# A change to a kernel

A Trainium2 kernel in raw Bass. Each change is traced through the code before it is run; then its result is given, and at the end why.

## The inputs

From the reference program:

~~~python
kernel_name = 'mk_vit_tower_cls_d4_tok_img768_r4_22caa5'
~~~

The reference program's inputs, by name, type and shape:

~~~text
x: float32 [64, 3, 84, 84]
cls_tok: float32 [1, 1, 192]
L0_tok_conv_w: float32 [192, 3, 16, 16]
L0_tok_conv_b: float32 [192]
L0_tok_pos_table: float32 [1024, 192]
L0_attn_qA: float32 [192, 48]
L0_attn_qB: float32 [48, 192]
L0_attn_kA: float32 [192, 48]
L0_attn_kB: float32 [48, 192]
L0_attn_vA: float32 [192, 48]
L0_attn_vB: float32 [48, 192]
L0_attn_o_w: float32 [192, 192]
L0_ffn_gate_w: float32 [192, 32]
L0_ffn_gate_b: float32 [32]
L0_ffn_w1: float32 [32, 192, 768]
L0_ffn_b1: float32 [32, 768]
L0_ffn_w2: float32 [32, 768, 192]
L0_ffn_b2: float32 [32, 192]
L1_attn_qkv_w: float32 [2304, 192]
L1_attn_proj_w: float32 [192, 768]
L1_attn_proj_b: float32 [192]
L1_attn_tab_kv: float32 [30, 64]
L1_attn_tab_kh: float32 [30, 64]
L1_attn_tab_vv: float32 [30, 64]
L1_attn_tab_vh: float32 [30, 64]
L1_ffn_Wg: float32 [192, 8]
L1_ffn_W1: float32 [8, 192, 768]
L1_ffn_b1: float32 [8, 768]
L1_ffn_W2: float32 [8, 768, 192]
L1_ffn_b2: float32 [8, 192]
L2_attn_qkv_w: float32 [576, 192]
L2_attn_proj_w: float32 [192, 192]
L2_attn_proj_b: float32 [192]
L2_attn_rand_matrix: float32 [12, 16, 32]
L2_ffn_ln1_g: float32 [192]
L2_ffn_ln1_b: float32 [192]
L2_ffn_in_w: float32 [576, 192]
L2_ffn_in_b: float32 [576]
L2_ffn_out_w: float32 [192, 192]
L2_ffn_out_b: float32 [192]
L2_ffn_mlp_w1: float32 [192, 768]
L2_ffn_mlp_b1: float32 [768]
L2_ffn_mlp_w2: float32 [768, 192]
L2_ffn_mlp_b2: float32 [192]
L2_ffn_ln2_g: float32 [192]
L2_ffn_ln2_b: float32 [192]
L2_ffn_gate_w: float32 [4, 192]
L2_ffn_gate_b: float32 [4]
L2_ffn_exp_w1: float32 [4, 192, 768]
L2_ffn_exp_b1: float32 [4, 768]
L2_ffn_exp_w2: float32 [4, 768, 192]
L2_ffn_exp_b2: float32 [4, 192]
L3_attn_Wq: float32 [192, 192]
L3_attn_bq: float32 [192]
L3_attn_Wk: float32 [192, 192]
L3_attn_bk: float32 [192]
L3_attn_Wv: float32 [192, 192]
L3_attn_bv: float32 [192]
L3_attn_Wo: float32 [192, 192]
L3_attn_bo: float32 [192]
L3_ffn_g1: float32 [192]
L3_ffn_b1: float32 [192]
L3_ffn_g2: float32 [192]
L3_ffn_b2: float32 [192]
L3_ffn_Wr: float32 [192]
L3_ffn_br: float32 []
L3_ffn_Wq: float32 [192, 192]
L3_ffn_bq: float32 [192]
L3_ffn_Wk: float32 [192, 192]
L3_ffn_bk: float32 [192]
L3_ffn_Wv: float32 [192, 192]
L3_ffn_bv: float32 [192]
L3_ffn_Wo: float32 [192, 192]
L3_ffn_bo: float32 [192]
L3_ffn_Wm: float32 [192, 192]
L3_ffn_bm: float32 [192]
L3_ffn_W1: float32 [192, 768]
L3_ffn_bf1: float32 [768]
L3_ffn_W2: float32 [768, 192]
L3_ffn_bf2: float32 [192]
~~~

## The kernel

This version passes the check below. Parts that the changes do not touch are left out, as marked.

~~~python
import numpy as np
import concourse.bass as bass
from concourse import mybir
from contextlib import ExitStack
F32 = mybir.dt.float32
F32R = mybir.dt.float32r
I32 = mybir.dt.int32
ALU = mybir.AluOpType
ACT = mybir.ActivationFunctionType
AX = mybir.AxisListType
D = 192
DA = 128
# ... lines 13 to 16 left out
TILES = TOK // 128
HID = 768
HC = HID // 128
PIX = 768
BLOCKS = [(0, 3), (3, 3), (6, 3), (9, 4)]
RAW = 2 * HID + HC * D
# ... lines 23 to 28 left out
        self.sem, self.at = sem, at
# ... lines 30 to 39 left out
        self.at, self.n = {}, 0
        for name, width in spec:
            self.at[name] = (self.n, width)
            self.n += width
    def __getitem__(self, name):
        a, w = self.at[name]
        return slice(a, a + w)
    def lo(self, name):
        return self.at[name][0]
SHAPE_COLS = Columns([("ident", 128), ("head16", 6), ("head32", 3), ("head64", 2), ("cos", SLOT), ("sin", SLOT),
                      ("causal", SLOT), ("halfnorm", D), ("rowcol", 10), ("outside", 1), ("order8", 8)])
DATA_COLS = Columns([("L0_b1", 32 * HC), ("L1_b1", 8 * HC), ("L2m_b1", HC), ("L2e_b1", 4 * HC), ("L3_b1", HC),
                     ("L2f_qb", 2), ("L2f_kb", 2), ("L3a_qb", 2), ("L3a_kb", 2), ("L3f_qb", 2), ("L3f_kb", 2),
                     ("L2f_vb", 2), ("L3a_vb", 2), ("L3f_vb", 2),
                     ("L1_ob", 2), ("L2a_ob", 2), ("L2f_ob", 2), ("L3a_ob", 2), ("L3f_ob", 2),
                     ("ln_L2f1", 4), ("ln_L2f2", 4), ("ln_L3f1", 4), ("ln_L3f2", 4),
                     ("L0_g", 64), ("L1_g", 16), ("L2_g", 8), ("L3_r", 4),
                     ("L0_b2", D), ("L1_b2", D), ("L2e_b2", D),
                     ("rand", 2 * D), ("tabk", 40), ("tabv", 64)])
ROW_COLS = Columns([("ones", 128), ("L0_gb", 32), ("L1_gb", 8), ("L2_gb", 4),
                    ("L3_br", 2), ("L2m_b2", D), ("L3_b2", D),
                    ("L3_bo", D), ("L3_bm", D)])
def vit_tower(nc, a, out, stop=99):
    ctx = ExitStack()
    def sb(name, shape, dt=F32, scope=None):
        return (scope or ctx).enter_context(nc.sbuf_tensor(name, shape, dt))
    def pb(name):
        return ctx.enter_context(nc.psum_tensor(name, [128, 512], F32))
    signals = {}
    def signal(name, start=START):
        signals[name] = Signal(ctx.enter_context(nc.semaphore(name)), start)
        return signals[name]
    with ctx:
        h_tok = sb("h_tok", [128, TILES, D])
        y_tok = sb("y_tok", [128, TILES, D])
        n_tok = sb("n_tok", [128, TILES, D])
        feat = sb("feat", [128, 2, TOK])
        XP = TOK + 8
        xa_hi = sb("xa_hi", [128, XP], F32R)
        xa_lo = sb("xa_lo", [128, XP], F32R)
        xb = sb("xb", [128, XP], F32R)
        shp = sb("shp", [128, SHAPE_COLS.n])
        dat = sb("dat", [128, DATA_COLS.n])
        row = sb("row", [1, ROW_COLS.n])
        gate = sb("gate", [128, TILES, 32])
        gate_t = feat[0:32, 1, :]
        gsc = feat[:, 0, :].rearrange("p (k n) -> p k n", k=4)
        stats = sb("stats", [128, TILES, 6])
        mv = sb("mv", [128, TILES, 2])
        rstd = sb("rstd", [128, 4, TILES])
# ... lines 90 to 102 stand in the diff
        pix = sb("pix", [128, PIX // 128, TOK], scope=cv)
        conv_w = sb("conv_w", [128, PIX // 128, D], scope=cv)
# ... lines 105 to 111 stand in the diff
        sb("wp_narrow_low", [128, NARROW], F32R, nr)
        spare_low = sb("spare_low", [128, AW - NARROW], scope=nr)
        nr.close()
        at = ExitStack()
        wp_hi = sb("wp_hi", [128, AW], F32R, at)
        wp_lo = sb("wp_lo", [128, AW], F32R, at)
        xs = sb("xs", [128, 3, 2, 128], F32R, at)
        o_hi = sb("o_hi", [128, 6 * 208], F32R, at)
        o_lo = sb("o_lo", [128, 6 * 208], F32R, at)
        rw = ExitStack()
        wp_raw = sb("wp_raw", [128, AW], scope=rw)
        low = sb("low", [48, 3 * 256 + 5 * D], scope=rw)
        rw.close()
        q_t = sb("q_t", [128, 4 * 424], scope=at)
        k_t = sb("k_t", [128, 4, 416], scope=at)
        k_x = sb("k_x", [128, 12 * 416], scope=at)
        v_x = sb("v_x", [128, 2 * 1536 + 128], scope=at)
        z_t = [sb(f"z_t{j}", [128, 12, SLOT], scope=at) for j in range(2)]
        p_t = [sb(f"p_t{j}", [128, 12, 32], scope=at) for j in range(2)]
        p_x = [sb(f"p_x{j}", [128, 12, 32], scope=at) for j in range(2)]
        o_f = sb("o_f", [128, 2 * 6 * 208], scope=at)
        m12 = sb("m12", [128, 4, 12], scope=at)
        rel = [sb(f"rel{j}", [128, 12, 20], scope=at) for j in range(2)]
        bits = sb("bits", [128, 12, SLOT], scope=at)
        rel_u = sb("rel_u", [128, 2, 12, 5], scope=at)
        rel_a = sb("rel_a", [128, 12, 32], scope=at)
        at.close()
        bank = [pb(f"bank{j}") for j in range(8)]
        pix_in = [ctx.enter_context(nc.semaphore(f"pix_in{c}")) for c in range(PIX // 128)]
        names = ["consts_in", "conv_in", "phase_done", "dve_step", "act_step", "pool_step",
                 "w_in0", "w_in1", "w_split", "h_full", "h_act", "h_split", "y_full", "y_used", "att_in",
                 "job_full", "job_used", "staged", "bd_zero", "bd_full", "qk_ready", "s_full", "s_used", "z_full", "p_full",
                 "px_full", "av_full", "av_used", "t_full", "t_used", "out_done", "bridge", "k_done",
                 "o_split", "it_dve", "holds", "root", "normed", "hi_full", "scale_full", "lo_full", "hi_step", "rel_table", "att_hi", "att_ready"]
        s = {n: signal(n) for n in names}
        s["consts_in"].at = s["w_in0"].at = s["w_in1"].at = s["att_in"].at = s["out_done"].at = s["bridge"].at = 0
        s["phase_done"].at = s["conv_in"].at = 0
        phases = []
        def base(**adds):
            b = {k: signals[k].at for k in adds}
            for k, v in adds.items():
                signals[k].at += v
            return b
        def hold(eng):
            eng.sem_inc(s["holds"].sem, 1)
        def chain(eng, sig, n):
            def link(ins):
# ... lines 159 to 162 left out
        def beside(phase, *others):
            def in_turn(parts):
                def run_parts(eng):
                    for part in parts:
                        part(eng)
                return run_parts
            all_of = (phase,) + others
            return {kind: in_turn([ph[kind] for ph in all_of if kind in ph]) for kind in
                    ("sync", "tensor", "scalar", "vector", "gpsimd") if any(kind in ph for ph in all_of)}
# ... lines 172 to 176 left out
        def conv_phase():
# ... lines 178 to 195 left out
                    pe.wait_ge(s["job_used"].sem, b["job_used"] + t - 7)
# ... lines 197 to 199 left out
            def vector(dve):
                dve.wait_ge(s["consts_in"].sem, 16 * CONSTS)
                for t in range(TILES):
                    dve.wait_ge(s["job_full"].sem, b["job_full"] + t + 1)
                    nc.vector.tensor_tensor(h_tok[:, t, :], bank[t % 8][:, 0:D], tok0[:, t, :],
                                            ALU.add).then_inc(s["job_used"].sem, 1)
            phases.append(dict(tensor=tensor, vector=vector))
        def norm_phase(src, dst, *others):
# ... lines 208 to 234 left out
            phases.append(beside(dict(vector=vector, scalar=scalar), *others))
# ... lines 236 to 240 left out
        def features_phase(src, *others, ln=None, norm_of=None):
            b = base(t_full=4, t_used=4, dve_step=2 * TILES + 4, root=4, normed=4, hi_full=4, scale_full=4, lo_full=4, hi_step=8 if ln else 0)
# ... lines 243 to 245 left out
            def tensor(pe):
                for i, (t0, n) in enumerate(TBLK):
                    if norm_of is not None:
# ... lines 249 to 255 left out
            def scalar(act):
# ... lines 257 to 261 left out
                def normalise(i):
                    t0, n = TBLK[i]
                    act.wait_ge(s["scale_full"].sem, b["scale_full"] + i + 1)
                    for t in range(t0, t0 + n):
                        ins = nc.scalar.activation(src[:, t, :], norm_of[:, t, :], ACT.Identity,
                                                   bias=rstd[:, 3, t:t + 1], scale=rstd[:, 2, t:t + 1])
                    ins.then_inc(s["normed"].sem, 1)
                def high(i):
                    t0, n = TBLK[i]
                    act.wait_ge(s["t_full"].sem, b["t_full"] + i + 1)
                    for part in range(2):
                        src_p = banks(i, n)[part]
                        c = slice(128 * t0, 128 * (t0 + n))
                        for o in ((feat[:, part, c],) if ln else ((xa_hi, xb)[part][:, c],)):
                            if ln:
                                g = DATA_COLS.lo(ln) + part
# ... lines 278 to 282 left out
                if norm_of is not None:
# ... lines 284 to 286 left out
                    normalise(0)
                    root(2)
                    normalise(1)
                    root(3)
                    high(0)
                    normalise(2)
                    normalise(3)
# ... lines 294 to 297 left out
            def vector(dve):
                def statistics(i):
                    t0, n = TBLK[i]
                    first = b["dve_step"] + 2 * t0 + i
                    for t in range(t0, t0 + n):
                        nc.vector.bn_stats(stats[:, t, :], norm_of[:, t, :]).then_inc(s["dve_step"].sem, 1)
# ... lines 304 to 318 left out
                if norm_of is not None:
# ... lines 320 to 327 left out
                for i, (t0, n) in enumerate(TBLK):
# ... lines 329 to 331 left out
                    va, vb = (feat[:, 0, c], feat[64:128, 1, c]) if ln else (pa, pbk[64:128, :])
                    if ln:
# ... lines 334 to 339 left out
            if norm_of is None:
                for name in ("dve_step", "root", "normed", "scale_full", "t_used"):
                    signals[name].at = b[name]
            phases.append(beside(dict(tensor=tensor, scalar=scalar, vector=vector), *others))
# ... lines 344 to 349 left out
        def gates(E, g_col, gb_col, kind):
# ... lines 351 to 364 left out
                pe.wait_ge(s["job_used"].sem, b["job_used"] + 4)
# ... lines 366 to 387 left out
                        .then_inc(s["job_used"].sem, 1)
# ... lines 389 to 404 left out
                dve.wait_ge(s["job_full"].sem, b["job_full"] + 5)
                lg = bank[0][:, 0:TILES * E].rearrange("p (t e) -> p t e", e=E)
                link(nc.vector.tensor_copy(v3(3), lg))
                mx = sml[:, 0:TILES]
                def first_of(eq_src, target, dst):
                    order = shp[:, SHAPE_COLS["order8"]][:, 0:E].unsqueeze(1).to_broadcast(n3)
                    link(nc.vector.tensor_tensor(dst, eq_src, bc(target.unsqueeze(2), n3), ALU.is_equal))
                    link(nc.vector.tensor_tensor(dst, dst, order, ALU.mult))
                    link(nc.vector.tensor_reduce(sml[:, 48:48 + TILES], dst, AX.X, ALU.max))
                    link(nc.vector.tensor_tensor(dst, dst, bc(sml[:, 48:48 + TILES].unsqueeze(2), n3),
                                                 ALU.is_equal))
                link(nc.vector.tensor_reduce(mx, v3(3), AX.X, ALU.max))
                if kind != "top2":
                    link(nc.vector.tensor_tensor(v3(0), v3(3), bc(mx.unsqueeze(2), n3), ALU.subtract))
                    dve.wait_ge(s["act_step"].sem, b["act_step"] + 1)
                    link(nc.vector.tensor_reduce(sml[:, 16:16 + TILES], v3(1), AX.X, ALU.add))
                    link(nc.vector.reciprocal(sml[:, 32:32 + TILES], sml[:, 16:16 + TILES]))
                    inv = bc(sml[:, 32:32 + TILES].unsqueeze(2), n3)
                    if kind == "softmax":
                        link(nc.vector.tensor_tensor(G, v3(1), inv, ALU.mult))
                    else:
                        first_of(v3(3), mx, v3(2))
                        link(nc.vector.tensor_tensor(G, v3(2), inv, ALU.mult))
                else:
                    m2 = sml[:, 64:64 + TILES]
                    first_of(v3(3), mx, v3(2))
                    link(nc.vector.tensor_scalar(v3(1), v3(2), -BIG, None, ALU.mult))
                    link(nc.vector.tensor_tensor(v3(1), v3(1), v3(3), ALU.add))
                    link(nc.vector.tensor_reduce(m2, v3(1), AX.X, ALU.max))
                    link(nc.vector.tensor_copy(v3(3), v3(1)))
                    first = gsc[:, 0, 256:256 + TILES * E].rearrange("p (t e) -> p t e", e=E)
                    link(nc.vector.tensor_copy(first, v3(2)))
                    link(nc.vector.tensor_tensor(gsc[:, 0, 0:TILES], m2, mx, ALU.subtract))
                    dve.wait_ge(s["act_step"].sem, b["act_step"] + 1)
                    e2 = gsc[:, 1, 0:TILES]
                    link(nc.vector.tensor_scalar(sml[:, 16:16 + TILES], e2, 1.0, None, ALU.add))
                    link(nc.vector.reciprocal(sml[:, 32:32 + TILES], sml[:, 16:16 + TILES]))
                    link(nc.vector.tensor_tensor(sml[:, 80:80 + TILES], e2, sml[:, 32:32 + TILES], ALU.mult))
                    first_of(v3(3), m2, v3(2))
                    link(nc.vector.tensor_tensor(v3(2), v3(2), bc(sml[:, 80:80 + TILES].unsqueeze(2), n3),
                                                 ALU.mult))
                    link(nc.vector.tensor_tensor(first, first, bc(sml[:, 32:32 + TILES].unsqueeze(2), n3),
                                                 ALU.mult))
                    link(nc.vector.tensor_tensor(G, first, v3(2), ALU.add))
                assert n[0] == b["dve_step"] + steps
                dve.sem_inc(s["job_full"].sem, 1)
            return dict(tensor=(logits, turn), scalar=(exponents, keep_turned), vector=vector)
# ... lines 452 to 458 stand in the diff
                split_weights(pool, b, 0, 0, 0)
            return dict(sync=sync), dict(gpsimd=gpsimd), b
        def split_weights(pool, b, e, j, i, before_low=None):
            w_in, at = ((s["w_in0"], b["w_in0"]), (s["w_in1"], b["w_in1"]))[j]
            pool.wait_ge(w_in.sem, at + 16 * (i + 1))
            hold(pool)
            r1 = raw[j][:, 0:2 * HID].rearrange("p (k n) -> p k n", k=2)
            r2 = raw[j][:, 2 * HID:RAW].rearrange("p (c n) -> p c n", c=HC)
            nc.gpsimd.tensor_copy(w1_hi[j][:, :, :], r1).then_inc(s["w_split"].sem, 1)
            nc.gpsimd.tensor_copy(w2[j][:, :, 0:D], r2).then_inc(s["w_split"].sem, 1)
            if before_low:
                before_low()
            pool.wait_ge(s["w_split"].sem, b["w_split"] + 4 * e + 1)
            nc.gpsimd.tensor_tensor(w1_lo[j][:, :, :], r1, w1_hi[j][:, :, :].bitcast(F32),
                                    ALU.subtract).then_inc(s["w_split"].sem, 1)
            pool.wait_ge(s["w_split"].sem, b["w_split"] + 4 * e + 2)
            nc.gpsimd.tensor_tensor(w2[j][:, :, D:2 * D], r2, w2[j][:, :, 0:D].bitcast(F32),
                                    ALU.subtract).then_inc(s["w_split"].sem, 1)
        def experts_phase(E, dram, b1_col, b2_col, res, func, weights, gating=None):
            b = base(h_full=24 * E, h_act=24 * E, h_split=24 * E, y_full=TILES * (E + 1),
                     y_used=TILES * (E + 1), dve_step=(24 + TILES) * E)
            b.update(weights)
            w_in = [s["w_in0"], s["w_in1"]]
            STEPS = 24 + TILES
            def is_first(e):
                return isinstance(e, int) and e == 0
            def over_experts(eng, body, first=0):
                body(0, 0, 0)
                if E > 1:
                    body(1, 1, 0)
                    with eng.Fori(0, E // 2 - 1) as i:
                        body(2 * i + 2, 0, i + 1)
                        body(2 * i + 3, 1, i + 1)
            def sync(sp):
                if E > 2:
                    with sp.Fori(0, E // 2 - 1) as i:
                        for j in range(2):
                            sp.wait_ge(s["w_split"].sem, b["w_split"] + 4 * (2 * i + j + 1))
                            sp.dma_start(raw[j][:, :], dram[bass.ds(2 * i + j + 2, 1)]
                                         .rearrange("o p n -> p (o n)")).then_inc(w_in[j].sem, 16)
            def gpsimd(pool):
                def next_weights(e, j, i):
                    pool.wait_ge(s["h_split"].sem, b["h_split"] + 24 * e + 12)
                    def before_low():
                        pool.wait_ge(s["h_split"].sem, b["h_split"] + 24 * e + 24)
                        hold(pool)
                    split_weights(pool, b, e + 1, j, i, before_low)
# ... lines 506 to 510 left out
            def tensor(pe):
# ... lines 512 to 525 left out
                def up(e, j, k):
                    t0, nt = BLOCKS[k]
                    c = slice(128 * t0, 128 * (t0 + nt))
                    for m in range(HC):
# ... lines 530 to 536 left out
                def down(e, j, k):
                    t0, nt = BLOCKS[k]
                    for t in range(nt):
# ... lines 540 to 545 left out
                        for m in range(HC):
                            nc.tensor.matmul(o[:, 0:2 * D], hid_hi[k % 2][:, m, c], w2[j][:, m, :],
                                             start=m == 0, stop=False)
                            ins = nc.tensor.matmul(o[:, 0:D], hid_lo[k % 2][:, m, c], w2[j][:, m, 0:D],
                                                   start=False, stop=m == HC - 1)
# ... lines 551 to 561 left out
            def scalar(act):
# ... lines 563 to 565 left out
                def body(e, j, i):
                    for k, (t0, nt) in enumerate(BLOCKS):
                        for m in range(HC):
# ... lines 569 to 573 left out
                            bias = dat[:, col:col + 1] if E == 1 else dat[:, bass.ds(HC * e + col, 1)]
# ... lines 575 to 580 left out
            def vector(dve):
                if gating:
                    gating["vector"](dve)
                def add_second_biases():
                    for t in range(TILES):
                        dve.wait_ge(s["y_full"].sem, b["y_full"] + t + 1)
                        nc.vector.tensor_tensor(res[:, t, :], bank[t % 4][:, 0:D], res[:, t, :],
                                                ALU.add).then_inc(s["y_used"].sem, 1)
                def split(e, j, k):
# ... lines 590 to 595 left out
                    for m in range(HC):
# ... lines 597 to 599 left out
                        nc.vector.tensor_copy(hid_hi[k % 2][:, m, 0:w], h).then_inc(s["dve_step"].sem, 1)
                        dve.wait_ge(s["dve_step"].sem, b["dve_step"] + STEPS * e + 6 * k + m + 1
                                    + (BLOCKS[k - 1][0] if k > 1 else 0))
                        nc.vector.tensor_tensor(hid_lo[k % 2][:, m, 0:w], h,
                                                hid_hi[k % 2][:, m, 0:w].bitcast(F32),
                                                ALU.subtract).then_inc(s["h_split"].sem, 1)
                def gather(e, j, k):
                    t0, nt = BLOCKS[k]
                    for t in range(t0, t0 + nt):
# ... lines 609 to 612 left out
                        nc.vector.scalar_tensor_tensor(res[:, t, :], o[:, 0:D], g, res[:, t, :], ALU.mult,
# ... lines 614 to 616 left out
                        nc.vector.scalar_tensor_tensor(res[:, t, :], o[:, D:2 * D], g, res[:, t, :], ALU.mult,
                                                       ALU.add).then_inc(s["y_used"].sem, 1)
                def body(e, j, i):
                    split(e, j, 0)
                    if is_first(e):
                        add_second_biases()
                    for k in range(1, 4):
                        split(e, j, k)
# ... lines 625 to 627 left out
            phases.append(dict(tensor=tensor, scalar=scalar, vector=vector, gpsimd=gpsimd, sync=sync))
        def quantise_phase(x):
            b = base(dve_step=10, t_full=1, job_full=1)
            v = x[:, :, :].rearrange("p t d -> p (t d)")
            q = y_tok[:, :, :].rearrange("p t d -> p (t d)")
# ... lines 633 to 656 left out
            phases.append(dict(tensor=tensor, vector=vector))
        def route_phase():
# ... lines 659 to 670 left out
            def sync(sp):
                sp.wait_ge(s["phase_done"].sem, 3 * ROUTE[0])
                sp.dma_start(k_x[0:IMG, 1800:1800 + SLOT * SLOT], a["earlier"]).then_inc(s["bridge"].sem, 16)
                sp.wait_ge(s["job_used"].sem, b["job_used"] + 4)
                sp.dma_start(turn_d[0:1, :], s_row).then_inc(s["bridge"].sem, 16)
                sp.wait_ge(s["bridge"].sem, b["bridge"] + 32)
                sp.dma_start(s26, by_image(0)).then_inc(s["bridge"].sem, 16)
                sp.wait_ge(s["dve_step"].sem, b["dve_step"] + 9)
                sp.dma_start(by_image(1), w26).then_inc(s["bridge"].sem, 16)
                sp.dma_start(by_image(2), m26).then_inc(s["bridge"].sem, 16)
                sp.wait_ge(s["bridge"].sem, b["bridge"] + 80)
                sp.dma_start(w_row, turn_d[1:2, :]).then_inc(s["bridge"].sem, 16)
                sp.dma_start(m_row, turn_d[2:3, :]).then_inc(s["bridge"].sem, 16)
# ... lines 684 to 693 left out
                    pe.wait_ge(s["job_used"].sem, b["job_used"] + (4 if x < 4 else x + 1))
# ... lines 695 to 702 left out
                        .then_inc(s["job_used"].sem, 1)
# ... lines 704 to 737 left out
                            "p (c m t) -> p c m t", c=2, t=SLOT), AX.X, ALU.add).then_inc(s["job_used"].sem, 1)
                        dve.wait_ge(s["job_used"].sem, b["job_used"] + 4 + x + 1)
# ... lines 740 to 746 left out
                        t.then_inc(s["job_used"].sem, 1)
                        dve.wait_ge(s["job_used"].sem, b["job_used"] + 4 + x + 1)
# ... lines 749 to 754 left out
                            .then_inc(s["job_used"].sem, 1)
                        dve.wait_ge(s["job_used"].sem, b["job_used"] + 4 + x + 1)
# ... lines 757 to 762 left out
            phases.append(dict(tensor=tensor, scalar=scalar, vector=vector, sync=sync))
        mask_b = spare_low[:, 0:TOK]
        mask_row = wp_hi[0:1, MIXED_END:MIXED_END + TOK]
        bias_hi, bias_lo = (wp_hi[0:1, MIXED_END + TOK + D * j:MIXED_END + TOK + D * j + D] for j in range(2))
        ROUTE = [0]
        def add_phase(dst, src):
            def vector(dve):
                nc.vector.tensor_tensor(dst[:, :, :], dst[:, :, :], src[:, :, :], ALU.add)
            phases.append(dict(vector=vector))
        def attention_weights(cfg, after):
            cols = 2 * cfg.C + (cfg.no + (2 if cfg.mix else 0)) * D
            low_rank = cfg.low_rank
            b = base(att_in=32 if low_rank else 16, att_hi=1, att_ready=1, pool_step=1, lo_full=0, job_full=10 if low_rank else 0,
                     job_used=10 if low_rank else 0)
            n, QW = 4 * cfg.G * SLOT, 4 * cfg.G * SLOT + 8
            pads = [xs[:, p, :, :].rearrange("p j (m s) -> p (j m) s", s=32)[:, :, SLOT:32] for p in range(3)] + [p[:, :, SLOT:32] for p in p_t] + [v_x[:, :]]
            pads += [q_t[:, 0:cfg.no_q * QW].rearrange("p (c n) -> p c n", n=QW)[:, :, n:QW], rel_a[:, :, 20:32]]
            def sync(sp):
                sp.wait_ge(s["phase_done"].sem, 3 * after)
                if low_rank:
                    sp.dma_start(low[:, :], a[cfg.dram + "_low"]).then_inc(s["att_in"].sem, 16)
                    sp.dma_start(wp_raw[:, 2 * cfg.C:cols], a[cfg.dram]).then_inc(s["att_in"].sem, 16)
                else:
                    sp.dma_start(wp_raw[:, 0:cols], a[cfg.dram]).then_inc(s["att_in"].sem, 16)
            def tensor(pe):
                if not low_rank:
                    return
                pe.wait_ge(s["att_in"].sem, b["att_in"] + 32)
                pe.wait_ge(s["lo_full"].sem, b["lo_full"] + 4)
                for m in range(5):
                    f = (0, 0, 1, 1, 2)[m]
                    for k in range(2):
                        n = 2 * m + k
                        if n >= 4:
                            pe.wait_ge(s["job_used"].sem, b["job_used"] + n - 3)
                        nc.tensor.matmul(bank[n % 4][:, 0:D], low[:, 256 * f + 128 * k:256 * f + 128 * k + 128],
                                         low[:, 768 + D * m:768 + D * m + D], start=True, stop=True)\
                            .then_inc(s["job_full"].sem, 1)
            def scalar(act):
                for m in range(5 if low_rank else 0):
                    for k in range(2):
                        n = 2 * m + k
                        act.wait_ge(s["job_full"].sem, b["job_full"] + n + 1)
                        c = k * cfg.C + D * m
                        nc.scalar.activation(wp_raw[:, c:c + D], bank[n % 4][:, 0:D], ACT.Identity)\
                            .then_inc(s["job_used"].sem, 1)
                act.wait_ge(s["att_in"].sem, b["att_in"] + (32 if low_rank else 16))
                if low_rank:
                    act.wait_ge(s["job_used"].sem, b["job_used"] + 10)
                nc.scalar.activation(wp_hi[:, 0:cols], wp_raw[:, 0:cols], ACT.Identity)\
                    .then_inc(s["att_hi"].sem, 1)
            def gpsimd(pool):
                for m in pads[:-2] + pads[-1:]:
                    nc.gpsimd.memset(m.bitcast(F32) if m.dtype == F32R else m, 0.0)
                pool.wait_ge(s["att_hi"].sem, b["att_hi"] + 1)
                nc.gpsimd.tensor_tensor(wp_lo[:, 0:cols], wp_raw[:, 0:cols], wp_hi[:, 0:cols].bitcast(F32),
                                        ALU.subtract).then_inc(s["pool_step"].sem, 1)
# ... lines 820 to 826 stand in the diff
            W = H * d
            halves = 2 if W > 512 else 1
            HH, WH = H // halves, W // halves
            qk = cfg.qk
            qk_order = sorted(range(len(qk)), key=lambda y: qk[y][0][0] != "k")
            rel_kind = cfg.kind == "rel"
            kq = {"causal": [("qk", 0, 1)], "performer": [("fk", 0, 1)]}.get(cfg.kind, [("k", 0, 1), ("q", 0, 1)])
            if G == 4:
                order = [("qk", 0, 1)] if cfg.kind == "performer" else []
                order += [("exp", 2, 0), ("bd", 1, 0), ("values", 0, 0), ("v", 2, 0), ("scores", 3, 0)] + kq
# ... lines 837 to 853 stand in the diff
            half = len(qk) // 2
            projected = {"qk": qk_order, "k": qk_order[:half], "q": qk_order[half:]}
            jobs = []
            for name, i, g in turns(order):
                if name in projected:
                    jobs += [("qk", i, y) for y in projected[name]]
                elif name in ("fq", "fk"):
                    jobs += [(name, i, c) for c in range(4)]
                elif name == "v":
                    jobs += [("v", G * i + g, v) for v in range(halves)]
                elif name == "scores" and rel_kind:
                    jobs.append(("rel", G * i + g, 0))
                elif name == "mass":
                    jobs.append(("mass", G * i + g, 0))
                elif name == "out":
                    jobs += [("out", i, 0), ("out", i, 1)]
            at = {job: y for y, job in enumerate(jobs)}
            last_qk = ("fq", 3) if cfg.kind == "performer" else ("qk", qk_order[-1])
            def added_back(i, g):
                first, end = n * i // 128, n * (i + 1) // 128
                middle = first + 2 if G == 4 else end
                return range(first, middle) if g == 0 else range(middle, end)
            av_banks, back_banks = ((0, 1), (2, 3)) if G == 4 else ((0, 1, 2), (3,))
            NA, NB = len(av_banks), len(back_banks)
            C = cfg.dve_steps
            b = base(job_full=len(jobs), job_used=len(jobs), staged=3 * 16, bd_zero=1, bd_full=16, k_done=NI, s_full=16,
                     s_used=16, z_full=16, p_full=16, px_full=16, av_full=16 * halves, av_used=16 * halves,
                     o_split=NI, it_dve=C * NI, qk_ready=2 * NI, rel_table=5 * rel_kind, t_full=TILES, t_used=TILES)
            s_free, s_free_at = (s["z_full"], b["z_full"]) if cfg.kind == "softmax" else (s["s_used"], b["s_used"])
            heads = shp[0:R, SHAPE_COLS[{16: "head16", 32: "head32", 64: "head64"}[cfg.R // HCH]]]
            def w_part(w, k, c0, m):
                return w[:, k * cfg.C + c0:k * cfg.C + c0 + m]
            def w_pair(w, c0, m):
                return [w_part(w, 0, c0, m), w_part(w, 1, c0, m)]
            def qcols(c):
                return slice(c * QW, c * QW + n)
            def wo(w, k, c0):
                return w[:, 2 * cfg.C + k * D + c0:2 * cfg.C + k * D + c0 + 128]
            def bank_of(x):
                return bank[6 + x % 2]
            q_turned = spare[0:R, 0:2 * n]
            k_feat = spare[0:R, 0:4 * n]
            squares = spare[0:R, 4 * n:8 * n]
            mixed = wp_hi[:, NARROW:NARROW + 3 * n].rearrange("p (c n) -> p c n", c=3)
            k_flat = k_feat if cfg.kind == "performer" else k_t[0:R, :, :].rearrange("p c n -> p (c n)")
            rel_table = k_x[:, 2560:2816]
            rel_mass = [k_x[:, 2816 + 384 * j:3200 + 384 * j] for j in range(2)]
            def k_chunk(c):
# ... lines 902 to 904 left out
            p_bd = [n_tok[:, :, :].rearrange("p t d -> p (t d)")[:, 104 * H * j:104 * H * (j + 1)]
# ... lines 906 to 909 left out
            def gpsimd(pool):
                nc.gpsimd.memset(n_tok[:, :, :], 0.0).then_inc(s["bd_zero"].sem, 1)
# ... lines 912 to 926 left out
            def tensor(pe):
                pe.wait_ge(s["att_ready"].sem, ready)
                def job(*name):
                    pe.wait_ge(s["job_used"].sem, b["job_used"] + at[name] - 1)
                    return bank_of(at[name])
                def used(*name):
                    pe.wait_ge(s["job_used"].sem, b["job_used"] + at[name] + 1)
                def scores(i, g):
# ... lines 935 to 948 left out
                    ins.then_inc(s["s_full"].sem, 1)
# ... lines 950 to 966 left out
                def values(t, g):
# ... lines 968 to 972 left out
                    for v in range(halves):
# ... lines 974 to 992 left out
                        ins.then_inc(s["av_full"].sem, 1)
# ... lines 994 to 1051 left out
                for name, i, g in turns(order):
# ... lines 1053 to 1060 left out
                    elif name == "scores":
                        scores(i, g)
                        if rel_kind:
                            rel_scores(i, g)
                    elif name == "values":
                        values(G * i + g, g)
                    elif name == "out":
                        project_out(i)
                    elif name == "back":
                        add_back(i, g)
            def scalar(act):
# ... lines 1072 to 1085 left out
                            ins.then_inc(s["job_used"].sem, 1)
# ... lines 1087 to 1094 left out
                        ins.then_inc(s["job_used"].sem, 1)
                    if cfg.kind == "performer":
                        act.wait_ge(s["job_used"].sem, b["job_used"] + at["qk", i, qk_order[-1]] + 1)
# ... lines 1098 to 1107 left out
                            .then_inc(s["job_used"].sem, 1)
                def value_projection(t):
                    j = t % 2
                    for v in range(halves):
                        p = job("v", t, v)[:, 0:WH]
                        if v == 0 and t > 1:
                            act.wait_ge(s["av_full"].sem, b["av_full"] + halves * (t - 1))
# ... lines 1115 to 1125 left out
                        ins.then_inc(s["job_used"].sem, 1)
                def blocks(t, g):
                    act.wait_ge(s["px_full"].sem, b["px_full"] + t + 1)
                    if t > 1:
                        act.wait_ge(s["av_full"].sem, b["av_full"] + halves * (t - 1))
# ... lines 1131 to 1137 left out
                        .then_inc(s["job_used"].sem, 1)
# ... lines 1139 to 1141 left out
                        .then_inc(s["job_used"].sem, 1)
# ... lines 1143 to 1147 left out
                def values(i, g):
# ... lines 1149 to 1153 left out
                    for v in range(halves):
                        act.wait_ge(s["av_full"].sem, b["av_full"] + halves * t + v + 1)
# ... lines 1156 to 1174 left out
                        ins.then_inc(s["job_used"].sem, 1)
                exps = cfg.kind in ("softmax", "rel", "causal")
                for name, i, g in turns(order):
# ... lines 1178 to 1183 left out
                    elif name == "bd":
# ... lines 1185 to 1187 left out
                    elif name == "scores" and rel_kind:
                        rel_scores(G * i + g, g)
                    elif name == "values":
                        values(i, g)
                    elif name == "exp" and exps:
# ... lines 1193 to 1195 left out
            def vector(dve):
# ... lines 1197 to 1204 left out
                def spread(i):
                    if cfg.kind == "causal":
                        dve.wait_ge(s["job_used"].sem, b["job_used"] + at["qk", i, qk_order[-1]] + 1)
# ... lines 1208 to 1218 left out
                        dve.wait_ge(s["job_used"].sem, b["job_used"] + at[last] + 1)
# ... lines 1220 to 1229 left out
                def shift(t, g):
# ... lines 1231 to 1234 left out
                    dve.wait_ge(s["s_full"].sem, b["s_full"] + t + 1)
# ... lines 1236 to 1268 left out
                        dve.wait_ge(s["job_used"].sem, b["job_used"] + at["rel", t, 0] + 1)
# ... lines 1270 to 1299 left out
                def normalise(t, g):
# ... lines 1301 to 1330 left out
                        tick(nc.vector.scalar_tensor_tensor(first, bc(sm.unsqueeze(2), n2), outside,
                                                            bc(p[:, :, 0:1], n2), ALU.mult, ALU.add))
                    dve.wait_ge(s["bd_full"].sem, b["bd_full"] + t - 1)
                    nc.vector.transpose(p_x[j][:, 0:H, :].rearrange("p h s -> p (h s)"),
                                        p_t[j][:, 0:H, :].rearrange("p h s -> p (h s)"))\
                        .then_inc(s["px_full"].sem, 1)
                def split_result(i):
                    o_f = result(i)
                    if i:
                        dve.wait_ge(s["job_used"].sem, b["job_used"] + at["out", i - 1, 1] + 1)
                    dve.wait_ge(s["av_used"].sem, b["av_used"] + halves * G * (i + 1))
                    if cfg.mix:
                        of3 = o_f[:, 0:2 * n].rearrange("p (c n) -> p c n", c=2)
                        link(nc.vector.tensor_tensor(of3, of3, mask_b[:, n * i:n * i + n].unsqueeze(1)
                                                     .to_broadcast([128, 2, n]), ALU.mult))
                        hold(dve)
                        nc.vector.tensor_copy(mixed[:, 0, :], feat[:, 0, n * i:n * i + n])
                        link(nc.vector.tensor_copy(mixed[:, 2, :], feat[:, 1, n * i:n * i + n]))
                        nc.vector.tensor_tensor(mixed[:, 1, :], feat[:, 0, n * i:n * i + n],
                                                mixed[:, 0, :].bitcast(F32), ALU.subtract)
                        nc.vector.tensor_tensor(mixed[64:128, 2, :], feat[64:128, 1, n * i:n * i + n],
                                                mixed[64:128, 2, :].bitcast(F32), ALU.subtract)
                    link(nc.vector.tensor_copy(o_hi[:, 0:no * n], o_f[:, 0:no * n]))
                    if no == 2:
                        nc.vector.tensor_tensor(o_hi[64:128, n:2 * n], o_f[64:128, n:2 * n],
                                                o_hi[64:128, n:2 * n].bitcast(F32), ALU.subtract)
                    m = n if no == 2 else no * n
                    nc.vector.tensor_tensor(o_lo[:, 0:m], o_f[:, 0:m], o_hi[:, 0:m].bitcast(F32), ALU.subtract)\
                        .then_inc(s["o_split"].sem, 1)
                def add_back(i, g):
                    for y in added_back(i, g):
                        dve.wait_ge(s["t_full"].sem, b["t_full"] + y + 1)
                        nc.vector.tensor_tensor(res[:, y, :], bank[back_banks[y % NB]][:, 0:D], res[:, y, :],
                                                ALU.add).then_inc(s["t_used"].sem, 1)
                for name, i, g in turns(dve_order):
                    if name == "spread":
                        spread(i)
                    elif name == "shift":
                        shift(G * i + g, g)
                    elif name == "normalise":
                        normalise(G * i + g, g)
                    elif name == "split":
                        split_result(i)
                    elif name == "back":
                        add_back(i, g)
                assert done[0] == b["it_dve"] + C * NI, (cfg.dram, (done[0] - b["it_dve"]) / NI)
            for name, uses in (("s_used", cfg.kind != "softmax"), ("z_full", cfg.kind in ("softmax", "rel", "causal")),
                               ("p_full", cfg.kind != "performer"),
# ... lines 1379 to 1385 stand in the diff
                    lambda x: 96 * x, 4 * D, 5 * D, 25, scale=32 ** -0.5, low_rank=True)
        l1 = Attention("L1_att", "rel", 12, 64, 2, [(k, c) for k in ("q", "k") for c in range(6)],
                    lambda x: 128 * x, 12 * 128, 18 * 128, 65, scale=0.125, ob="L1_ob", no=6, R=128, NC=6)
        l2a = Attention("L2_att", "performer", dve_steps=17, ob="L2a_ob", NC=4, **std)
        l2f = Attention("L2_fat", "softmax", dve_steps=17, scale=0.25, bias="L2f", vb="L2f_vb", ob="L2f_ob", **std)
# ... lines 1391 to 1418 stand in the diff
        add_phase(h_tok, y_tok)
        norm_phase(h_tok, n_tok, attention_weights(l3a, len(phases)))
        quantise_phase(n_tok)
        features_phase(n_tok)
        attention(l3a, h_tok)
        norm_phase(h_tok, y_tok)
        features_phase(n_tok, ln="ln_L3f1", norm_of=y_tok)
# ... lines 1426 to 1434 stand in the diff
        loads = [(shp[:, :], a["shape_pack"]), (dat[:, :], a["data_pack"]), (row[:, :], a["row_pack"]),
                 (tok0[:, :, :], a["tok0"])]
        CONSTS = len(loads)
        started = [n for n in names if signals[n] and n not in
                   ("consts_in", "conv_in", "w_in0", "w_in1", "att_in", "out_done", "bridge", "phase_done", "holds")]
        def run(eng, kind):
            for n, ph in enumerate(phases):
                if kind in ph:
                    ph[kind](eng)
                if kind != "gpsimd":
                    eng.drain().then_inc(s["phase_done"].sem, 1)
                eng.wait_ge(s["phase_done"].sem, 3 * (n + 1))
        @block.sync
        def _(sp):
            for dst, src in ((conv_w[:, :, :], a["conv_w"]), (conv_row[:, :], a["conv_row"])):
                sp.dma_start(dst, src).then_inc(s["conv_in"].sem, 16)
            for c in range(PIX // 128):
                sp.dma_start(pix[:, c, :], a["pixels"][:, c, :]).then_inc(pix_in[c], 16)
            for dst, src in loads:
                sp.dma_start(dst, src).then_inc(s["consts_in"].sem, 16)
            for ph in phases:
                if "sync" in ph:
                    ph["sync"](sp)
            sp.wait_ge(s["phase_done"].sem, 3 * len(phases))
            sp.dma_start(out, h_tok[:, :, :]).then_inc(s["out_done"].sem, 16)
            sp.wait_ge(s["out_done"].sem, 16)
        @block.gpsimd
        def _(pool):
            for n in started:
                pool.sem_inc(signals[n].sem, START)
            run(pool, "gpsimd")
        @block.scalar
        def _(act):
            run(act, "scalar")
        @block.vector
        def _(dve):
            run(dve, "vector")
        @block.tensor
        def _(pe):
            run(pe, "tensor")
def pad2(w):
    o = np.zeros((128, 2, w.shape[1]), w.dtype)
    o[:, 0] = w[:DA]
    o[:DB, 1] = w[DA:]
    o[DB:, 1] = w[DA:]
    return o
def shape_pack():
# ... lines 1482 to 1508 left out
def expert_pack(w1, w2):
    E = w1.shape[0]
    o = np.zeros((E, 128, RAW), w1.dtype)
    v = o[:, :, :2 * HID].reshape(E, 128, 2, HID)
# ... lines 1513 to 1515 left out
    o[:, :, :2 * HID] = v.reshape(E, 128, 2 * HID)
    o[:, :, 2 * HID:] = w2.reshape(E, HC, 128, D).transpose(0, 2, 1, 3).reshape(E, 128, HC * D)
    return o
def chunked_bias(b):
    return b.reshape(-1, HC, 128).transpose(2, 0, 1).reshape(128, -1)
def layout(i):
# ... lines 1522 to 1541 left out
    for name, gg, bb in (("ln_L2f1", g["L2_ffn_ln1_g"], g["L2_ffn_ln1_b"]), ("ln_L2f2", g["L2_ffn_ln2_g"], g["L2_ffn_ln2_b"]),
                         ("ln_L3f1", g["L3_ffn_g1"], g["L3_ffn_b1"]), ("ln_L3f2", g["L3_ffn_g2"], g["L3_ffn_b2"])):
# ... lines 1544 to 1585 left out
    arrays = {
# ... lines 1587 to 1591 left out
        "L0_exp": expert_pack(g["L0_ffn_w1"], g["L0_ffn_w2"]),
        "L1_exp": expert_pack(g["L1_ffn_W1"], g["L1_ffn_W2"]),
        "L2_mlp": expert_pack(g["L2_ffn_mlp_w1"][None], g["L2_ffn_mlp_w2"][None]),
        "L2_exp": expert_pack(g["L2_ffn_exp_w1"], g["L2_ffn_exp_w2"]),
        "L3_mlp": expert_pack(g["L3_ffn_W1"][None], g["L3_ffn_W2"][None]),
# ... lines 1597 to 1632 left out
~~~

## The check

Each version is built for the chip and then run in the instruction-level simulator with its race detector on. The run must end, and the outputs must be finite and agree with the reference within bounds. A version can fail by a data race, a semaphore race, a deadlock, NaN or inf, wrong values, a read of memory that it has not written, or a refusal by the build. The simulator fills memory that was never written with NaN and refuses most reads of bytes that still belong to an earlier tile. The race detector takes semaphore waits and drains, with what follows from them, as order. Queue order serves between TensorE's matmuls and transposes, except in the row-tile case below; on another engine it does not order a compute instruction's write after an earlier compute instruction's read, whatever the distance. It also counts as data races, when nothing orders them, two engines on one PSUM bank and 32-partition quadrant, reads included; two matmuls from different row tiles of one tiling mode into one bank and quadrant; and two Pool instructions in which different Q7 cores both read or both write the same 16 partitions, the cores being counted from each operand's start partition. A wait on an engine's compute instruction covers its earlier compute instructions. Most reads of SBUF or PSUM bytes last written under another tensor's name are refused, padding included.

## Change 1, to the kernel above

~~~diff
--- before.py
+++ after.py
@@ -90,13 +90,18 @@
         sml = sb("sml", [128, 160])
         gw_hi = sb("gw_hi", [128, 2, 32], F32R)
         gw_lo = sb("gw_lo", [128, 2, 32], F32R)
+        AW, NARROW, MIXED_END = 5760, 2304, 3584
+        XS = 3 * 2 * 128
+        RAW_AT = 2 * AW + XS + 2 * 6 * 208
         ex = ExitStack()
-        raw = [sb(f"raw{j}", [128, RAW], scope=ex) for j in range(2)]
         w1_hi = [sb(f"w1_hi{j}", [128, 2, HID], F32R, ex) for j in range(2)]
         w1_lo = [sb(f"w1_lo{j}", [128, 2, HID], F32R, ex) for j in range(2)]
         w2 = [sb(f"w2_{j}", [128, HC, 2 * D], F32R, ex) for j in range(2)]
+        hid_hi = [sb("hid_hi0", [128, HC, 512], F32R, ex)]
+        sb("ex_pad", [128, RAW_AT - 4 * 2 * HID - 4 * HC * D - HC * 512], scope=ex)
+        raw = [sb(f"raw{j}", [128, RAW], scope=ex) for j in range(2)]
         hid = [sb(f"hid{j}", [128, 512], scope=ex) for j in range(3)]
-        hid_hi = [sb(f"hid_hi{j}", [128, HC, 512], F32R, ex) for j in range(2)]
+        hid_hi.append(sb("hid_hi1", [128, HC, 512], F32R, ex))
         hid_lo = [sb(f"hid_lo{j}", [128, HC, 512], F32R, ex) for j in range(2)]
         ex.close()
         cv = ExitStack()
@@ -105,7 +110,6 @@
         tok0 = sb("tok0", [128, TILES, D], scope=cv)
         conv_row = sb("conv_row", [1, TOK + D], scope=cv)
         cv.close()
-        AW, NARROW, MIXED_END = 5760, 2304, 3584
         nr = ExitStack()
         sb("wp_narrow", [128, NARROW], F32R, nr)
         spare = sb("spare", [128, AW - NARROW], scope=nr)
@@ -452,7 +456,7 @@
         def expert_weights(E, dram, after):
             b = base(w_split=4 * E, w_in0=16 * ((E + 1) // 2), w_in1=16 * (E // 2))
             def sync(sp):
-                sp.wait_ge(s["phase_done"].sem, 3 * after)
+                sp.wait_ge(s[after[0]].sem, after[1])
                 for e in range(min(E, 2)):
                     sp.dma_start(raw[e][:, :], dram[e]).then_inc((s["w_in0"], s["w_in1"])[e].sem, 16)
             def gpsimd(pool):
@@ -820,7 +824,7 @@
                 pool.wait_ge(s["pool_step"].sem, b["pool_step"] + 1)
                 nc.gpsimd.memset(pads[-2], 0.0).then_inc(s["att_ready"].sem, 1)
             return dict(sync=sync, tensor=tensor, scalar=scalar, gpsimd=gpsimd)
-        def attention(cfg, res):
+        def attention(cfg, res, *others):
             G, R, NC, HCH, H, d, no = cfg.G, cfg.R, cfg.NC, cfg.HCH, cfg.H, cfg.d, cfg.no
             NI, n = IMG // (4 * G), 4 * G * SLOT
             QW = n + 8
@@ -837,17 +841,17 @@
                 order += [("exp", 3, 0), ("bd", 2, 0), ("values", 1, 0), ("v", 3, 0)]
                 order += [("fq", 0, 1)] if cfg.kind == "performer" else []
                 order += [("out", 0, -1), ("scores", 0, 1), ("bd", 3, 0), ("exp", 0, 1), ("values", 2, 0), ("v", 0, 1),
-                          ("back", 0, -1), ("scores", 1, 1), ("exp", 1, 1), ("bd", 0, 1), ("values", 3, 0),
+                          ("back", 0, -1), ("scores", 1, 1), ("bd", 0, 1), ("exp", 1, 1), ("values", 3, 0),
                           ("v", 1, 1), ("back", 1, -1), ("scores", 2, 1)]
                 dve_order = [("normalise", 1, 0), ("split", 0, -1), ("shift", 3, 0), ("normalise", 2, 0),
-                             ("spread", 0, 1), ("normalise", 3, 0), ("back", 0, -1), ("shift", 0, 1),
-                             ("back", 1, -1), ("shift", 1, 1), ("normalise", 0, 1), ("shift", 2, 1)]
+                             ("spread", 0, 1), ("normalise", 3, 0), ("shift", 0, 1), ("normalise", 0, 1),
+                             ("back", 0, -1), ("shift", 1, 1), ("back", 1, -1), ("shift", 2, 1)]
             else:
                 order = [("k", 0, 1), ("bd", 0, 0), ("mass", 0, 0), ("q", 0, 1), ("scores", 0, 1), ("values", 0, 0),
                          ("v", 0, 1), ("out", 0, -1), ("bd", 1, 0), ("mass", 1, 0), ("exp", 0, 1), ("scores", 1, 1),
                          ("values", 1, 0), ("v", 1, 1), ("back", 0, -1), ("exp", 1, 1)]
                 dve_order = [("normalise", 0, 0), ("split", 0, -1), ("spread", 0, 1), ("normalise", 1, 0),
-                             ("shift", 0, 1), ("back", 0, -1), ("shift", 1, 1)]
+                             ("shift", 0, 1), ("shift", 1, 1), ("back", 0, -1)]
             def turns(steps):
                 return [(name, i + ahead, g) for i in range(-1, NI + 1) for name, g, ahead in steps
                         if 0 <= i + ahead < NI]
@@ -1379,7 +1383,7 @@
                                ("qk_ready", cfg.kind == "performer")):
                 if not uses:
                     signals[name].at = b[name]
-            phases.append(dict(tensor=tensor, scalar=scalar, vector=vector, gpsimd=gpsimd))
+            phases.append(beside(dict(tensor=tensor, scalar=scalar, vector=vector, gpsimd=gpsimd), *others))
         qk4 = [("q", 0), ("q", 1), ("k", 0), ("k", 1)]
         std = dict(H=12, d=16, G=4, qk=qk4, qcol=lambda x: 96 * x, vcol=2 * D, C=3 * D)
         l0 = Attention("L0_att", "causal", 6, 32, 4, [(k, c) for k in ("q", "qr", "k", "kr") for c in range(2)],
@@ -1391,28 +1395,30 @@
         l3a = Attention("L3_att", "log2", dve_steps=41, bias="L3a", vb="L3a_vb", ob="L3a_ob", **std)
         l3f = Attention("L3_fat", "softmax", dve_steps=19, scale=0.25, bias="L3f", vb="L3f_vb", ob="L3f_ob", mix=True,
                      **std)
+        def scores_done():
+            return "s_full", signals["s_full"].at + 16
         conv_phase()
         features_phase(n_tok, attention_weights(l0, 1), norm_of=h_tok)
-        load, split, w = expert_weights(32, a["L0_exp"], len(phases) + 1)
-        attention(l0, h_tok)
-        features_phase(n_tok, load, split, norm_of=h_tok)
+        load, split, w = expert_weights(32, a["L0_exp"], scores_done())
+        attention(l0, h_tok, load)
+        features_phase(n_tok, split, norm_of=h_tok)
         g = gates(32, "L0_g", "L0_gb", "softmax")
         experts_phase(32, a["L0_exp"], "L0_b1", "L0_b2", h_tok, ACT.Gelu, w, g)
         features_phase(n_tok, attention_weights(l1, len(phases)), norm_of=h_tok)
-        load, split, w = expert_weights(8, a["L1_exp"], len(phases) + 1)
-        attention(l1, h_tok)
-        features_phase(n_tok, load, split, norm_of=h_tok)
+        load, split, w = expert_weights(8, a["L1_exp"], scores_done())
+        attention(l1, h_tok, load)
+        features_phase(n_tok, split, norm_of=h_tok)
         g = gates(8, "L1_g", None, "top1")
         experts_phase(8, a["L1_exp"], "L1_b1", "L1_b2", h_tok, ACT.Silu, w, g)
         features_phase(n_tok, attention_weights(l2a, len(phases)), norm_of=h_tok)
         attention(l2a, h_tok)
         norm_phase(h_tok, y_tok, attention_weights(l2f, len(phases)))
         features_phase(n_tok, ln="ln_L2f1", norm_of=y_tok)
-        load, split, w = expert_weights(1, a["L2_mlp"], len(phases) + 1)
-        attention(l2f, y_tok)
-        features_phase(y_tok, load, split)
+        load, split, w = expert_weights(1, a["L2_mlp"], scores_done())
+        attention(l2f, y_tok, load)
+        features_phase(y_tok, split)
         experts_phase(1, a["L2_mlp"], "L2m_b1", "L2m_b2", y_tok, ACT.Gelu, w)
-        load, split, w = expert_weights(4, a["L2_exp"], len(phases))
+        load, split, w = expert_weights(4, a["L2_exp"], ("phase_done", 3 * len(phases)))
         features_phase(n_tok, load, split, ln="ln_L2f2", norm_of=y_tok)
         g = gates(4, "L2_g", "L2_gb", "top2")
         experts_phase(4, a["L2_exp"], "L2e_b1", "L2e_b2", y_tok, ACT.Gelu, w, g)
@@ -1426,9 +1432,9 @@
         ROUTE[0] = len(phases)
         route_phase()
         phases.append(attention_weights(l3f, len(phases)))
-        load, split, w = expert_weights(1, a["L3_mlp"], len(phases) + 1)
-        attention(l3f, y_tok)
-        features_phase(n_tok, load, split, ln="ln_L3f2", norm_of=y_tok)
+        load, split, w = expert_weights(1, a["L3_mlp"], scores_done())
+        attention(l3f, y_tok, load)
+        features_phase(n_tok, split, ln="ln_L3f2", norm_of=y_tok)
         experts_phase(1, a["L3_mlp"], "L3_b1", "L3_b2", y_tok, ACT.Gelu, w)
         add_phase(h_tok, y_tok)
         block = ctx.enter_context(nc.Block())
~~~

### Trace

1. The hunks, in order.
 - Layout: in scope `ex`, `raw` moves behind `hid_hi0` and a new `ex_pad`. `AW, NARROW, MIXED_END` move up, and `XS`, `RAW_AT` are new.
 - `expert_weights`: the sync wait takes a pair (semaphore, value).
 - `attention` gains `*others`.
 - G == 4: ("bd",0,1) and ("exp",1,1) swap, and `dve_order` changes. G == 2: `back` follows shift(1,1).
 - The attention phase becomes `beside(..., *others)`.
 - `scores_done()` returns s_full's current `at` + 16. Four loads move into attention phases (l0, l1, l2f, l3f), and L2_exp keeps its phase_done wait.

2. Layout in words per partition. w1_hi and w1_lo take 4·1536 = 6144. w2 takes 2·2304 = 4608. hid_hi0 takes 3072. The sum is 13824. RAW_AT = 2·5760 + 768 + 2·1248 = 14784, so ex_pad is 960, positive. raw[0] is 14784..17472 and raw[1] is 17472..20160. In scope `at`, wp_hi, wp_lo, xs, o_hi and o_lo end at exactly 14784. q_t is 14784..16480, k_t is 16480..18144, k_x is 18144..23136, and v_x follows. Thus raw covers q_t, k_t and the first 2016 words of k_x, while weights, v_x, z_t, p_t and o_f are spared. `ex` grows to 30912 words and `at`, the taller scope, already reaches about 32300, so no space is added.

3. Does the new layout put the split's targets on live bytes? `split` stays in the features phase. The pool enters it after `phase_done` of the attention phase, and w1_hi, w1_lo and w2 lie over wp_hi and part of wp_lo, all dead by then. hid_hi0 over xs, o_hi and o_lo is written only in experts_phase. This closes. In experts_phase the gap raw/hid_hi1 is only a new address.

4. Is the s_full count right? `scores_done()` is evaluated before `attention` calls `base(... s_full=16 ...)`, so at + 16 is the sixteenth score group of the coming attention. With G=4, NI=4 gives 16 groups, and with G=2, NI=8 gives 16. After the START that the pool adds, only TensorE increments it, in order. The w_in bases and the order on the sync queue are unchanged. The wait can be met and cannot be met early.

5. Do the G == 4 swaps deadlock? Take a middle turn, with t' the next turn's tiles. VectorE: normalise(3), shift(0'), normalise(0'), back(0), shift(1'), back(1), shift(2'). ScalarE: bd(3), exp(0'), values(2), v(0'), bd(0'), exp(1'), values(3). bd(0') waits px_full of normalise(0'), which stands behind shift(0') and needs exp(0'), already earlier on ScalarE. exp(1') needs shift(1'), which needs TensorE's scores(1'), placed after TensorE's back(0). The VectorE back(0) matches it in order. `bd_full + t - 1` asks for bd(t-2), here bd(2), already issued. bd(0') asks for av_full up to values(2), which TensorE issues before back(0). No cycle appears.

6. Does moving normalise(0') disturb the it_dve counts seen elsewhere? The ticks before spread(0') in each turn include the same set as before, since all swapped entries lie after spread. The final assertion sees the same total. Scratch use inside shift and normalise is on lines left out, so nothing more can be said. In the first turn, i = -1, only spread, shift 0, normalise 0, shift 1 and shift 2 run, and exp(0) precedes bd(0). In the last turn the ahead-1 entries drop out. For G == 2, shift(1') needs scores(1') and its rel job, both before TensorE's `back`. That also closes.

7. Now the moved load against attention's accesses. Softmax and causal first: after the sixteenth `ins.then_inc(s["s_full"].sem, 1)` TensorE has finished its score reads of q_t and k_x. Their producers precede those reads, and no later projection remains, as `turns` stops at i < NI. What follows includes bd, values, out and back, which use, among others, v_x, p_x, n_tok, o_f, o_hi and wp. The DMA can land there without meeting them.

8. Question for l1, kind "rel": is s_full 16 also the end of all readers of q_t? The printed TensorE loop is
 `elif name == "scores": scores(i, g)` then `if rel_kind: rel_scores(i, g)`.
 s_full is incremented at the end of `scores`, the line just before the left-out lines that hold `rel_scores`. The relative term is a separate job: `jobs.append(("rel", G * i + g, 0))`. It is drained by ScalarE's `rel_scores` and awaited by VectorE with `b["job_used"] + at["rel", t, 0] + 1`, apart from its s_full wait. So TensorE issues a further product for t = 15 after the increment that releases the load.

9. What does that product read? Its body is left out. `rel_table` (k_x 2560..2816) and `rel_mass` (k_x from 2816) lie beyond raw's 2016 words of k_x and are safe. A relative key score, though, is a product of queries with the key table, and q_t is the only printed query buffer. With n = 208 and QW = 216, its six chunks span words 0..1296, all inside raw[0]. No printed name offers another copy of q.

10. Does anything order the DMA after it? The load's only wait is `sp.wait_ge(s[after[0]].sem, after[1])` on s_full. A wait on a TensorE instruction covers earlier ones, while the rel matmuls of t = 15 are later. The Trainium skill on PSUM states that matmuls start and complete in program order, which places rel after the increment instead of before it. The earlier code waited for the whole attention phase, a wait now gone. In l1, E = 8, so both raw tiles are loaded and raw[0] goes first. The write to raw[0] and the rel read of q_t are unordered.

11. Weighing. Layout, counts and reordering hold on the printed lines. The remaining hazard is the L1 load into raw[0] against rel_scores(7, 1) reading q_t, with no semaphore between. Ordering analysis would see it on any timing. The reading of q_t itself rests on the evident purpose of left-out lines, which leaves some doubt. The forecast is a data race in the L1 attention phase.

Verdict before the run: it fails with a data race (chance of passing: 30 in 100).

### Result

The version failed with a data race.

~~~text
RaceCondition: Single-core race (core 0)
WRITE(raw0) without proper synchronization with prior op READ(q_t) which is PE instruction #11535, but this WRITE is only synchronized with PE instructions through #11534. The current op is SDMA packets on HWDGE queue of SP (qSPDynamicHW) engines 0,1,2,3,4,5,6,7,8,9,10,11,12,13,14,15 (#47 on engine 0).
Prior Instruction I-18164 :  PE Matmult wait:S[job_used]>=313 out=[dt.float32@bank7_set:[[512, 32], [1, 40]]] in=[dt.float32@dat_set+1372:[[1476, 128], [1, 40]], dt.float32@q_t_set+104:[[1696, 128], [1, 32]]] start_tensor_calc=True stop_tensor_calc=True tile_size=(128, 32) tile_position=(0, 0) 
Current Instruction I-108 :  SP DMACopy wait:S[s_full]>=96 out=[dt.float32@raw0_set:[[2688, 128], [1, 2688]]] in=[dt.float32@in_L1_exp_set:[[2688, 128], [1, 2688]]] queue=qSPDynamicHW mode=Copy oob_is_err=True cce_op=AluOpType.bypass single_packet=False ant_dge_precooked=True  update:S[w_in0]+=16
~~~

## Trying a fix

Steps 8 to 10 found it: PE #11535, the first rel matmul, reads q_t_set+104 after #11534, the last that S[s_full]>=96 covers, while SP DMACopy I-108 writes raw0. The repair here waits for rel job 15, whose index only `attention` knows.

~~~diff
--- before.py
+++ after.py
@@ -1384,5 +1384,8 @@
                 if not uses:
                     signals[name].at = b[name]
-            phases.append(beside(dict(tensor=tensor, scalar=scalar, vector=vector, gpsimd=gpsimd), *others))
+            def sync(sp):
+                if rel_kind:
+                    sp.wait_ge(s["job_full"].sem, b["job_full"] + at["rel", G * NI - 1, 0] + 1)
+            phases.append(beside(dict(tensor=tensor, scalar=scalar, vector=vector, gpsimd=gpsimd, sync=sync), *others))
         qk4 = [("q", 0), ("q", 1), ("k", 0), ("k", 1)]
         std = dict(H=12, d=16, G=4, qk=qk4, qcol=lambda x: 96 * x, vcol=2 * D, C=3 * D)
~~~

`beside` places this wait ahead of the load's s_full wait on SP. Job_full likely rises once per job, on TensorE, on the job's last matmul, so the count covers every rel read of q_t. In the attention phase TensorE does not wait for this load, so no cycle arises. The other kinds gain no wait. The risks are the left-out increments and a later reader of q_t, k_t or low k_x that the first race hid, in L1 or the later softmax loads. Chance of passing: 84 in 100.

The patched version passed the check.

The run confirms the missing order: with the wait on `job_full` the L1 load follows the last rel product. The patch cures the fault and keeps the layout, the moved loads and the reordering; it gives up only an L1 load start before that product. That each job raises `job_full` once, at its last matmul, was a guess at left-out lines, which the pass fits but does not single out. The patched version was not run on a chip.

## Why change 1 failed

The rule that decides is the check's: a wait on an engine's compute instruction covers that one and its earlier compute instructions, so a count raised by `scores` says nothing of the product issued after it. Before the change the L1 load waited for `phase_done` of the whole attention phase, behind every reader of `q_t`.

On a chip the DMA could overwrite queries still to be read, since the matmul also waits on `job_used`. How often is not run.

The trace in hindsight. Steps 8 to 10 decided it, and they hold. Step 9 rested on left-out lines for the read of `q_t`; the message confirms it, and it also confirms step 8's placing of the increment. Step 9 goes too far in calling `q_t` the only printed query buffer: `q_turned = spare[0:R, 0:2 * n]` is by its name another. That does not touch its conclusion, since the message names `q_t`. One statement in step 7 is false, that no later projection remains: with G == 4, `("v", 3, 0)` stands after `("scores", 3, 0)` in `order`, so in the last turn a value projection, and for the kinds that use it `exp`, still follows the sixteenth score group. The value projection fills `v_x`, which raw does not cover, so that step's conclusion stands. Steps 5 and 6 found no deadlock from the reordering, and the patched version, which keeps it, completes. Its pass also bears out step 7's conclusion for the loads of l0, l2f and l3f, which still wait on `scores_done()` alone.

To carry over. When a load's release moves from a phase end to one engine's semaphore, list every reader and writer of the overlaid buffer for each variant of the phase. Check that each is the instruction that raises the counted value, comes earlier on its engine (both being compute instructions), or is ordered before it by other waits or drains; where none of this holds for an access, add a wait that covers it.
